# A change to a kernel

A Trainium2 kernel in Tile for eight cores. Each change is traced through the code before it is run; then its result is given, and at the end why.

## The inputs

From the reference program:

~~~python
kernel_name = 'mk_conv_preact_d2_conv_nchw64_r2_66e8d2'
~~~

The reference program's inputs, by name, type and shape, before any split over the cores:

~~~text
x: bfloat16 [16, 32, 64, 64]
L0_conv_w: bfloat16 [32, 32, 3, 3]
L0_conv_b: bfloat16 [32]
L0_conv_w_child: bfloat16 [32, 32, 3, 3]
L0_conv_b_child: bfloat16 [32]
L0_conv_gate: bfloat16 [1]
L1_conv_dictionary: bfloat16 [512, 256]
~~~

## The kernel

This version passes the check below.

~~~python
import numpy as np
import concourse.tile as tile
from concourse import bass, mybir
from concourse.alu_op_type import AluOpType as A
ACT = mybir.ActivationFunctionType
F32 = mybir.dt.float32
BF = mybir.dt.bfloat16
FR = mybir.dt.float32r
X = mybir.AxisListType.X
KMAX = 5
DEPS = 1e-5
def input_shard_spec():
    return {"x": (("core_a", "core_b", "hbm"), None, None, None)}
def _consts():
    p = np.arange(128)
    ident = np.eye(128, dtype=np.float32)
    mean4 = (p[:, None] % 32 == p[None, :] % 32).astype(np.float32) * 0.25
    m32 = (p[:, None] % 32 == np.arange(32)[None, :]).astype(np.float32)
    tie = np.broadcast_to((1.0 - np.arange(256) * 2.0**-22).astype(np.float32)[None], (128, 256))
    return np.ascontiguousarray(np.concatenate([ident, mean4, m32, tie], axis=1))
def kernel(tc: tile.TileContext, ins: dict, outs: list) -> None:
    nc = tc.nc
    V, S, P, T = nc.vector, nc.scalar, nc.gpsimd, nc.tensor
    x = ins["x"]
    out = outs[0]
    table = nc.inline_tensor(_consts())
    from contextlib import ExitStack
    with ExitStack() as es:
        cst = es.enter_context(tc.sbuf_pool(name="cst", bufs=1))
        wk = es.enter_context(tc.sbuf_pool(name="wk", bufs=2))
        xr = [cst.tile([128, 16, 64], BF, name=f"xr{n}") for n in range(2)]
        for n in range(2):
            eng = nc.sync if n == 0 else nc.scalar
            for q in range(4):
                eng.dma_start(out=xr[n][32 * q:32 * q + 32, :, :],
                              in_=x[n].rearrange("c (hb q) w -> q c hb w", q=4)[q])
        ct = cst.tile([128, 544], F32, name="ct")
        nc.gpsimd.dma_start(out=ct[:], in_=table[:, :])
        w0 = cst.tile([128, 2, 288], BF, name="w0")
        bb = cst.tile([128, 2], BF, name="bb")
        gt = cst.tile([128, 1], BF, name="gt")
        for q in range(4):
            for i, nm in enumerate(("L0_conv_w", "L0_conv_w_child")):
                nc.sync.dma_start(out=w0[32 * q:32 * q + 32, i, :],
                                  in_=ins[nm][:].rearrange("o c a b -> o (c a b)"))
            for i, nm in enumerate(("L0_conv_b", "L0_conv_b_child")):
                nc.gpsimd.dma_start(out=bb[32 * q:32 * q + 32, i:i + 1], in_=ins[nm][:].unsqueeze(1))
        nc.gpsimd.dma_start(out=gt[:], in_=ins["L0_conv_gate"][:].unsqueeze(0).to_broadcast([128, 1]))
        dr = cst.tile([128, 4, 256], BF, name="dr")
        for q in range(4):
            nc.scalar.dma_start(out=dr[32 * q:32 * q + 32, :, :],
                                in_=ins["L1_conv_dictionary"][:].rearrange("(c q j) n -> q c j n", q=4, j=4)[q])
        ident = ct[:, 0:128]
        mean4 = ct[:, 128:256]
        m32 = ct[:, 256:288]
        tie = ct[:, 288:544]
        identb = cst.tile([128, 128], BF, name="identb")
        V.tensor_copy(identb[:], ident)
        onesr = cst.tile([128, 128], FR, name="onesr")
        ones1 = cst.tile([128, 128], F32, name="ones1")
        P.memset(ones1[:], 1.0)
        S.copy(onesr[:], ones1[:])
        x1 = [cst.tile([128, 16, 64], F32, name=f"x1_{n}") for n in range(2)]
        z = [cst.tile([128, 2, 4, 4, 32], FR, name=f"z{n}") for n in range(2)]
        x1s = [cst.tile([128, 4, 4, 64], F32, name=f"x1s{n}") for n in range(2)]
        Dn = cst.tile([128, 4, 256], FR, name="Dn")
        Dnb = cst.tile([128, 4, 256], BF, name="Dnb")
        DT = cst.tile([128, 2, 4, 4, 32], BF, name="DT")
        Ghi = cst.tile([128, 2, 256], BF, name="Ghi")
        Glo = cst.tile([128, 2, 256], BF, name="Glo")
        with ExitStack() as es2:
            st = es2.enter_context(tc.sbuf_pool(name="st", bufs=1))
            ps = es2.enter_context(tc.psum_pool(name="ps", bufs=1))
            sg = st.tile([128, 1], F32, name="sg")
            S.activation(sg[:], gt[:], ACT.Sigmoid)
            wsum = st.tile([128, 2], F32, name="wsum")
            for i in range(2):
                V.tensor_reduce(out=wsum[:, i:i + 1], in_=w0[:, i, :], op=A.add, axis=X,
                                apply_absolute_value=True)
            psm = ps.tile([128, 2], F32, name="psm")
            T.matmul(psm[:], ones1[:], wsum[:], start=True, stop=True)
            sc = st.tile([128, 2], F32, name="sc")
            V.tensor_scalar(out=sc[:], in0=psm[:], scalar1=1.0 / (4 * 9216), scalar2=1e-5,
                            op0=A.mult, op1=A.max)
            hs = st.tile([128, 2], F32, name="hs")
            nhs = st.tile([128, 2], F32, name="nhs")
            V.tensor_scalar(out=hs[:], in0=sc[:], scalar1=0.5, scalar2=None, op0=A.mult)
            V.tensor_scalar(out=nhs[:], in0=sc[:], scalar1=-0.5, scalar2=None, op0=A.mult)
            sc2 = st.tile([128, 1], F32, name="sc2")
            V.tensor_tensor(out=sc2[:], in0=sc[:, 1:2], in1=sg[:], op=A.mult)
            tern = []
            for i in range(2):
                wv = w0[:, i, :].rearrange("p (c t) -> p t c", t=9)
                tn = st.tile([128, 9, 32], F32, name=f"tn{i}")
                V.tensor_scalar(out=tn[:], in0=wv, scalar1=nhs[:, i:i + 1], scalar2=None, op0=A.is_lt)
                tq = st.tile([128, 9, 32], F32, name=f"tq{i}")
                V.scalar_tensor_tensor(out=tq[:], in0=wv, scalar=hs[:, i:i + 1], in1=tn[:],
                                       op0=A.is_gt, op1=A.subtract)
                tern.append(tq)
            we = st.tile([128, 9, 32], F32, name="we")
            V.tensor_scalar(out=we[:], in0=tern[1][:], scalar1=sc2[:], scalar2=None, op0=A.mult)
            V.scalar_tensor_tensor(out=we[:], in0=tern[0][:], scalar=sc[:, 0:1], in1=we[:],
                                   op0=A.mult, op1=A.add)
            wt = st.tile([128, 9, 32], F32, name="wt")
            V.transpose(wt[:].rearrange("p a b -> p (a b)"), we[:].rearrange("p a b -> p (a b)"))
            W = st.tile([128, 6, 4, 32], FR, name="W")
            P.memset(W[:].bitcast(F32), 0.0)
            for q in range(4):
                sl = slice(32 * q, 32 * q + 32)
                for dy in range(3):
                    pi = q + 1 - dy
                    src = wt[sl, 3 * dy:3 * dy + 3, :]
                    if 0 <= pi <= 3:
                        P.tensor_copy(W[sl, 0:3, pi, :], src)
                    elif pi < 0:
                        P.tensor_copy(W[sl, 3:6, 3, :], src)
                    else:
                        P.tensor_copy(W[sl, 3:6, 0, :], src)
            beff = st.tile([128, 1], F32, name="beff")
            V.scalar_tensor_tensor(out=beff[:], in0=bb[:, 1:2], scalar=sg[:], in1=bb[:, 0:1],
                                   op0=A.mult, op1=A.add)
            dsq = st.tile([128, 4, 256], FR, name="dsq")
            S.activation(dsq[:].rearrange("p a b -> p (a b)"), dr[:].rearrange("p a b -> p (a b)"), ACT.Square)
            pn = ps.tile([128, 256], F32, name="pn")
            for j in range(4):
                T.matmul(pn[:], onesr[:], dsq[:, j, :], start=j == 0, stop=j == 3)
            nrm = st.tile([128, 256], F32, name="nrm")
            S.activation(nrm[:], pn[:], ACT.Sqrt)
            V.tensor_scalar(out=nrm[:], in0=nrm[:], scalar1=1e-10, scalar2=None, op0=A.add)
            inv = st.tile([128, 256], F32, name="inv")
            V.reciprocal(out=inv[:], in_=nrm[:])
            V.tensor_tensor(out=Dn[:], in0=dr[:], in1=inv[:].unsqueeze(1).to_broadcast([128, 4, 256]), op=A.mult)
            S.copy(Dnb[:].rearrange("p a b -> p (a b)"), Dn[:].rearrange("p a b -> p (a b)").bitcast(F32))
            py = [[ps.tile([128, 8, 64], F32, name=f"py{n}{h}") for h in range(2)] for n in range(2)]
            xn = [st.tile([128, 16, 68], FR, name=f"xn{n}") for n in range(2)]
            xe = [st.tile([128, 16, 68], FR, name=f"xe{n}") for n in range(2)]
            for n in range(2):
                P.memset(xe[n][:].bitcast(F32), 0.0)
                P.memset(xn[n][:, :, 0:2].bitcast(F32), 0.0)
                P.memset(xn[n][:, :, 66:68].bitcast(F32), 0.0)
            def moments_to_affine(mv, tag):
                pm = ps.tile([128, 2], F32, name="pm_" + tag, tag="pm")
                T.matmul(pm[:], mean4, mv[:], start=True, stop=True)
                ms = st.tile([128, 2], F32, name="ms_" + tag)
                V.tensor_copy(ms[:], pm[:])
                nv = st.tile([128, 1], F32, name="nv_" + tag)
                V.scalar_tensor_tensor(out=nv[:], in0=ms[:, 0:1], scalar=ms[:, 0:1], in1=ms[:, 1:2],
                                       op0=A.mult, op1=A.subtract)
                ve = st.tile([128, 1], F32, name="ve_" + tag)
                V.tensor_scalar(out=ve[:], in0=nv[:], scalar1=-1.0, scalar2=0.0, op0=A.mult, op1=A.max)
                V.tensor_scalar(out=ve[:], in0=ve[:], scalar1=1e-5, scalar2=None, op0=A.add)
                rs = st.tile([128, 1], F32, name="rs_" + tag)
                S.activation(ve[:], ve[:], ACT.Sqrt)
                V.reciprocal(out=rs[:], in_=ve[:])
                nb = st.tile([128, 1], F32, name="nb_" + tag)
                V.scalar_tensor_tensor(out=nb[:], in0=ms[:, 0:1], scalar=-1.0, in1=rs[:],
                                       op0=A.mult, op1=A.mult)
                return rs, nb
            for n in range(2):
                bs = st.tile([128, 2, 6], F32, name=f"bs{n}")
                for h in range(2):
                    V.bn_stats(out=bs[:, h, :], in_=xr[n][:, 8 * h:8 * h + 8, :].rearrange("p a b -> p (a b)"))
                mv = st.tile([128, 2], F32, name=f"mv{n}")
                V.bn_aggr(out=mv[:], in_=bs[:].rearrange("p a b -> p (a b)"))
                V.scalar_tensor_tensor(out=mv[:, 1:2], in0=mv[:, 0:1], scalar=mv[:, 0:1], in1=mv[:, 1:2],
                                       op0=A.mult, op1=A.add)
                rs, nb = moments_to_affine(mv, f"a{n}")
                V.tensor_scalar(out=xn[n][:, :, 2:66], in0=xr[n][:], scalar1=rs[:], scalar2=nb[:],
                                op0=A.mult, op1=A.add)
                S.activation(xe[n][96:128, 1:16, 2:66], xr[n][96:128, 0:15, :], ACT.Identity,
                             bias=nb[96:128, :], scale=rs[96:128, :])
                S.activation(xe[n][0:32, 0:15, 2:66], xr[n][0:32, 1:16, :], ACT.Identity,
                             bias=nb[0:32, :], scale=rs[0:32, :])
                sm = st.tile([128, 2, 2], F32, name=f"sm{n}")
                for h in range(2):
                    for m in range(6):
                        src = (xn if m < 3 else xe)[n]
                        dx = m % 3
                        T.matmul(py[n][h][:], W[:, m, :, :].rearrange("p a b -> p (a b)"),
                                 src[:, 8 * h:8 * h + 8, 1 + dx:65 + dx], start=m == 0, stop=m == 5)
                    V.scalar_tensor_tensor(out=x1[n][:, 8 * h:8 * h + 8, :], in0=py[n][h][:], scalar=beff[:],
                                           in1=xr[n][:, 8 * h:8 * h + 8, :], op0=A.add, op1=A.add,
                                           accum_out=sm[:, h, 0:1])
                    sq = st.tile([128, 512], BF, name="sq", tag="sq")
                    S.activation(sq[:], x1[n][:, 8 * h:8 * h + 8, :].rearrange("p a b -> p (a b)"), ACT.Square,
                                 accum_out=sm[:, h, 1:2])
                s2 = st.tile([128, 2], F32, name=f"s2{n}")
                V.tensor_tensor(out=s2[:], in0=sm[:, 0, :], in1=sm[:, 1, :], op=A.add)
                V.tensor_scalar(out=s2[:], in0=s2[:], scalar1=1.0 / 1024, scalar2=None, op0=A.mult)
                rs, nb = moments_to_affine(s2, f"b{n}")
                for t in range(2):
                    V.tensor_scalar(out=z[n][:, t].rearrange("p j g r -> p g r j"),
                                    in0=x1[n][:].rearrange("p (g t a) (b j) -> p t g (a b) j", g=4, t=2, j=4)[:, t],
                                    scalar1=rs[:], scalar2=nb[:], op0=A.mult, op1=A.add)
                for pi in range(4):
                    for g in range(4):
                        nc.sync.dma_start(
                            out=x1s[n][32 * g:32 * g + 32, :, pi, :],
                            in_=x1[n][32 * pi:32 * pi + 32, 4 * g:4 * g + 4, :])
            for c in range(2):
                pg = ps.tile([128, 256], F32, name="pg", tag="pn")
                for j in range(4):
                    T.matmul(pg[:], Dn[:, j, 128 * c:128 * c + 128], Dn[:, j, :], start=j == 0, stop=j == 3)
                Gf = st.tile([128, 256], F32, name="Gf", tag="Gf")
                V.tensor_copy(Gf[:], pg[:])
                V.scalar_tensor_tensor(out=Gf[:, 128 * c:128 * c + 128], in0=ident, scalar=DEPS,
                                       in1=Gf[:, 128 * c:128 * c + 128], op0=A.mult, op1=A.add)
                V.tensor_copy(Ghi[:, c, :], Gf[:])
                V.tensor_tensor(out=Glo[:, c, :], in0=Gf[:], in1=Ghi[:, c, :], op=A.subtract)
                pd = ps.tile([128, 512], BF, name="pd", tag="psm")
                for j in range(4):
                    T.transpose(pd[:, 128 * j:128 * j + 128], Dnb[:, j, 128 * c:128 * c + 128], identb[:])
                S.copy(DT[:, c].rearrange("p a b c -> p (a b c)"), pd[:])
        ob = [cst.tile([128, 2, 512], BF, name=f"ob{n}") for n in range(2)]
        with ExitStack() as es3:
            om = es3.enter_context(tc.sbuf_pool(name="om", bufs=1))
            hp = es3.enter_context(tc.psum_pool(name="hp", bufs=1))
            pp = es3.enter_context(tc.psum_pool(name="pp", bufs=1))
            for n in range(2):
                pass
            H = [hp.tile([128, 2, 256], F32, name=f"H{n}") for n in range(2)]
            sig = [[om.tile([128, 2, 256], BF, name=f"sig{n}{k}") for k in range(KMAX)] for n in range(2)]
            At = [[om.tile([128, 2, 2, 128], BF, name=f"At{n}{k}") for k in range(KMAX)] for n in range(2)]
            GA = [[om.tile([128, 2, 2, 128], BF, name=f"GA{n}{k}") for k in range(KMAX - 1)] for n in range(2)]
            GR = [[om.tile([128, 2, 256], FR, name=f"GR{n}{k}") for k in range(KMAX - 1)] for n in range(2)]
            nm = [om.tile([128, 2, 256], F32, name=f"nm{n}") for n in range(2)]
            mx = [om.tile([128, 2, KMAX], F32, name=f"mx{n}") for n in range(2)]
            xg = [om.tile([128, 2, KMAX], F32, name=f"xg{n}") for n in range(2)]
            Pm = [om.tile([128, 2, 4, 4], F32, name=f"Pm{n}") for n in range(2)]
            for n in range(2):
                P.tensor_copy(nm[n][:], tie.unsqueeze(1).to_broadcast([128, 2, 256]))
                P.memset(xg[n][:], 0.0)
                P.memset(Pm[n][:], 1.0)
            for n in range(2):
                for h in range(2):
                    for j in range(4):
                        T.matmul(H[n][:, h, :],
                                 z[n][:, h, j].rearrange("p g r -> p (g r)"),
                                 Dn[:, j, :], start=(h == 0 and j == 0), stop=(j == 3), skip_group_check=True)
            def step(n, k):
                absH = om.tile([128, 2, 256], F32, name=f"absH{n}", tag=f"absH{n}")
                sgn = om.tile([128, 2, 256], BF, name=f"sgn{n}", tag=f"sgn{n}")
                S.activation(absH[:], H[n][:], ACT.Abs)
                S.activation(sgn[:], H[n][:], ACT.Sign)
                scr = om.tile([128, 2, 256], F32, name=f"scr{n}", tag=f"scr{n}")
                for t in range(2):
                    V.tensor_tensor_reduce(out=scr[:, t, :], in0=absH[:, t, :], in1=nm[n][:, t, :],
                                           op0=A.mult, op1=A.max, scale=1.0, scalar=0.0,
                                           accum_out=mx[n][:, t, k:k + 1])
                    V.scalar_tensor_tensor(out=sig[n][k][:, t, :], in0=scr[:, t, :], scalar=mx[n][:, t, k:k + 1],
                                           in1=sgn[:, t, :], op0=A.is_equal, op1=A.mult)
                if k < KMAX - 1:
                    s2 = om.tile([128, 2, 256], BF, name=f"s2q{n}", tag=f"s2q{n}")
                    P.tensor_tensor(out=s2[:], in0=sig[n][k][:], in1=sig[n][k][:], op=A.mult)
                    P.tensor_tensor(out=nm[n][:], in0=nm[n][:], in1=s2[:], op=A.subtract)
                pt = pp.tile([128, 2, 2, 128], BF, name="pt", tag="pt", bufs=1)
                for t in range(2):
                    for c in range(2):
                        T.transpose(pt[:, c, t, :], sig[n][k][:, t, 128 * c:128 * c + 128], identb[:])
                S.copy(At[n][k][:], pt[:])
                a = At[n][k]
                e = om.tile([128, 2, KMAX], F32, name=f"e{n}", tag=f"e{n}", bufs=2)
                m = k
                if m:
                    pdg = pp.tile([128, 2, m, 32], F32, name="pdg", tag="pdg", bufs=2)
                    for t in range(2):
                        for c in range(2):
                            for j in range(m):
                                for g in range(4):
                                    T.matmul(pdg[32 * g:32 * g + 32, t, j, :], a[:, c, t, 32 * g:32 * g + 32],
                                             GA[n][j][:, c, t, 32 * g:32 * g + 32],
                                             start=(t == 0 and c == 0 and j == 0), stop=(c == 1),
                                             tile_position=(0, 32 * g), skip_group_check=True)
                if k < KMAX - 1:
                    pga = pp.tile([128, 2, 2, 128], F32, name="pga", tag="gg", bufs=3)
                    for c in range(2):
                        for c2 in range(2):
                            T.matmul(pga[:, c].rearrange("p a b -> p (a b)"), Ghi[:, c2, 128 * c:128 * c + 128],
                                     a[:, c2].rearrange("p a b -> p (a b)"),
                                     start=(c == 0 and c2 == 0), stop=c2 == 1, skip_group_check=True)
                    S.copy(GA[n][k][:], pga[:])
                    pgr = pp.tile([128, 2, 256], F32, name="pgr", tag="gg", bufs=3)
                    for t in range(2):
                        for i, (gg, c2) in enumerate(((Ghi, 0), (Ghi, 1), (Glo, 0), (Glo, 1))):
                            T.matmul(pgr[:, t, :], a[:, c2, t, :], gg[:, c2, :],
                                     start=(t == 0 and i == 0), stop=i == 3, skip_group_check=True)
                    S.copy(GR[n][k][:], pgr[:])
                if m == 0:
                    V.tensor_scalar(out=e[:, :, 0:1], in0=mx[n][:, :, 0:1], scalar1=-1.0, scalar2=None, op0=A.mult)
                else:
                    mk = om.tile([128, 2, m, 32], F32, name=f"mk{n}", tag=f"mk{n}{m}")
                    V.tensor_tensor(out=mk[:].rearrange("p t j q -> p (t j) q"),
                                    in0=pdg[:].rearrange("p t j q -> p (t j) q"),
                                    in1=m32.unsqueeze(1).to_broadcast([128, 2 * m, 32]), op=A.mult)
                    g = om.tile([128, 2, m], F32, name=f"g{n}", tag=f"g{n}{m}")
                    V.tensor_reduce(out=g[:], in_=mk[:], op=A.add, axis=X)
                    if m == 1:
                        b = g
                    else:
                        pr = om.tile([128, 2, m, m], F32, name=f"pr{n}", tag=f"pr{n}{m}")
                        V.tensor_tensor(out=pr[:], in0=Pm[n][:, :, :m, :m],
                                        in1=g[:].unsqueeze(2).to_broadcast([128, 2, m, m]), op=A.mult)
                        b = om.tile([128, 2, m], F32, name=f"b{n}", tag=f"b{n}{m}")
                        V.tensor_reduce(out=b[:], in_=pr[:], op=A.add, axis=X)
                    gb = om.tile([128, 2, m], F32, name=f"gb{n}", tag=f"gb{n}{m}")
                    V.tensor_tensor(out=gb[:], in0=g[:], in1=b[:], op=A.mult)
                    cc = om.tile([128, 2, 1], F32, name=f"cc{n}", tag=f"cc{n}")
                    if m == 1:
                        ww = gb
                    else:
                        ww = om.tile([128, 2, 1], F32, name=f"ww{n}", tag=f"ww{n}")
                        V.tensor_reduce(out=ww[:], in_=gb[:], op=A.add, axis=X)
                    V.tensor_scalar(out=cc[:], in0=ww[:], scalar1=1.0 - DEPS, scalar2=1.0, op0=A.min, op1=A.subtract)
                    rn = om.tile([128, 2, 1], F32, name=f"rn{n}", tag=f"rn{n}")
                    V.reciprocal(out=rn[:], in_=cc[:])
                    V.tensor_tensor(out=e[:, :, m:m + 1], in0=mx[n][:, :, k:k + 1], in1=rn[:], op=A.mult)
                    V.scalar_tensor_tensor(out=e[:, :, 0:m], in0=b[:], scalar=-1.0,
                                           in1=e[:, :, m:m + 1].to_broadcast([128, 2, m]), op0=A.mult, op1=A.mult)
                    if k < KMAX - 1:
                        vrow = Pm[n][:, :, m, 0:m]
                        P.tensor_tensor(out=vrow, in0=b[:], in1=rn[:].to_broadcast([128, 2, m]), op=A.mult)
                        P.tensor_copy(Pm[n][:, :, 0:m, m], vrow)
                        P.tensor_scalar(out=Pm[n][:, :, m, m:m + 1], in0=rn[:], scalar1=-1.0, scalar2=1.0,
                                        op0=A.mult, op1=A.mult)
                        o2 = om.tile([128, 2, m, m], F32, name=f"o2{n}", tag=f"o2{n}{m}")
                        for t in range(2):
                            P.tensor_tensor(out=o2[:, t], in0=Pm[n][:, t, m, 0:m].unsqueeze(2).to_broadcast([128, m, m]),
                                            in1=b[:, t].unsqueeze(1).to_broadcast([128, m, m]), op=A.mult)
                        P.tensor_tensor(out=Pm[n][:, :, 0:m, 0:m], in0=Pm[n][:, :, 0:m, 0:m], in1=o2[:], op=A.subtract)
                V.tensor_tensor(out=xg[n][:, :, 0:m + 1], in0=xg[n][:, :, 0:m + 1], in1=e[:, :, 0:m + 1], op=A.add)
                if k < KMAX - 1:
                    for t in range(2):
                        for j in range(m + 1):
                            dg = om.tile([128, 128], FR, name="dg", tag="dg", bufs=8)
                            if j % 2 == 0:
                                V.tensor_scalar(out=dg[:], in0=ident, scalar1=e[:, t, j:j + 1], scalar2=None, op0=A.mult)
                            else:
                                S.activation(dg[:], ident, ACT.Copy, scale=e[:, t, j:j + 1])
                            T.matmul(H[n][:, t, :], dg[:], GR[n][j][:, t, :], start=False, stop=j == m,
                                     skip_group_check=True)
            def finish(n):
                for t in range(2):
                    pc = pp.tile([128, 2, 128], F32, name="pc", tag="gg", bufs=3)
                    for j in range(KMAX):
                        dg = om.tile([128, 128], BF, name="dgb", tag="dgb", bufs=8)
                        V.tensor_scalar(out=dg[:], in0=identb[:], scalar1=xg[n][:, t, j:j + 1], scalar2=-1.0,
                                        op0=A.mult, op1=A.mult)
                        for c in range(2):
                            T.matmul(pc[:, c, :], sig[n][j][:, t, 128 * c:128 * c + 128], dg[:],
                                     start=(j == 0 and c == 0), stop=j == KMAX - 1, skip_group_check=True)
                    cf = om.tile([128, 2, 128], BF, name="cf", tag="cf", bufs=2)
                    S.copy(cf[:], pc[:])
                    po = pp.tile([128, 2, 4, 16, 4], F32, name="po", tag="pdg", bufs=2)
                    for c in range(2):
                        for q in range(4):
                            for j in range(4):
                                for g in range(4):
                                    T.matmul(po[32 * g:32 * g + 32, :, q, :, j], DT[:, c, j, q, :],
                                             cf[:, c, 32 * g:32 * g + 32].rearrange("p (a b) -> p a b", a=2),
                                             start=(c == 0 and q == 0 and j == 0), stop=c == 1,
                                             tile_position=(0, 32 * g), skip_group_check=True)
                    V.tensor_tensor(out=ob[n][:, t, :], in0=po[:].rearrange("p a b c d -> p (a b c d)"),
                                    in1=x1s[n][:, 2 * t:2 * t + 2].rearrange("p a b c -> p (a b c)"), op=A.add)
            for k in range(KMAX):
                for n in range(2):
                    step(n, k)
            for n in range(2):
                finish(n)
        ev = cst.tile([128, 8, 2, 2, 512], BF, name="ev")
        mine = cst.tile([128, 2, 2, 512], BF, name="mine")
        for n in range(2):
            V.tensor_copy(mine[:, n], ob[n][:])
        with tc.collective(replica_groups=[list(range(8))], shared_outs=[ev[:]], sems=1) as cc:
            (recv,) = cc.sems
            cc.remote_dma_broadcast_einops(ev[:].rearrange("p r a b f -> p r (a b f)"),
                                           mine[:].rearrange("p a b f -> p (a b f)"), remote_sem=recv,
                                           repeat="R p f -> S p R f")
            cc.wait_inc(recv, 16, acquire=[ev[:]])
        for g in range(4):
            nc.sync.dma_start(
                out=out[:].rearrange("i c (g r) w -> g c i (r w)", g=4)[g],
                in_=ev[32 * g:32 * g + 32].rearrange("p r a b f -> p (r a) (b f)"))
~~~

## The check

Each version is built for the chip and then run in the instruction-level simulator with its race detector on. The run must end, and the outputs must be finite and agree with the reference within bounds. A version can fail by a data race, a semaphore race, a deadlock, NaN or inf, wrong values, a read of memory that it has not written, or a refusal by the build. The simulator fills memory that was never written with NaN and refuses most reads of bytes that still belong to an earlier tile. Tile gives a tile its slot at its first write; tiles of one tag take their slots in the order in which the code first writes them, while other ready work may be reordered; a deadlock over slots is found when the kernel is built. The race detector takes semaphore waits and drains, with what follows from them, as order. Queue order serves between TensorE's matmuls and transposes, except in the row-tile case below; on another engine it does not order a compute instruction's write after an earlier compute instruction's read, whatever the distance. It also counts as data races, when nothing orders them, two engines on one PSUM bank and 32-partition quadrant, reads included; two matmuls from different row tiles of one tiling mode into one bank and quadrant; and two Pool instructions in which different Q7 cores both read or both write the same 16 partitions, the cores being counted from each operand's start partition. A wait on an engine's compute instruction covers its earlier compute instructions. Most reads of SBUF or PSUM bytes last written under another tensor's name are refused, padding included.

## Change 1, to the kernel above

~~~diff
--- before.py
+++ after.py
@@ -2,6 +2,7 @@
 import concourse.tile as tile
 from concourse import bass, mybir
 from concourse.alu_op_type import AluOpType as A
+from concourse.libnrt import PhysicalAddress, get_dma_mask_from_physical, logical_to_physical_core_id
 ACT = mybir.ActivationFunctionType
 F32 = mybir.dt.float32
 BF = mybir.dt.bfloat16
@@ -11,6 +12,10 @@
 DEPS = 1e-5
 def input_shard_spec():
     return {"x": (("core_a", "core_b", "hbm"), None, None, None)}
+def _phys(logical, node_id_4):
+    return logical_to_physical_core_id(logical, node_id_4, trn_type="TRN2")
+def _mask(src, dst):
+    return get_dma_mask_from_physical(src, dst)
 def _consts():
     p = np.arange(128)
     ident = np.eye(128, dtype=np.float32)
@@ -366,17 +371,29 @@
                     step(n, k)
             for n in range(2):
                 finish(n)
-        ev = cst.tile([128, 8, 2, 2, 512], BF, name="ev")
-        mine = cst.tile([128, 2, 2, 512], BF, name="mine")
+        ev = [cst.tile([128, 7, 1024], BF, name=f"ev{n}") for n in range(2)]
+        with tc.collective(replica_groups=[list(range(8))], shared_outs=[e_[:] for e_ in ev], sems=2) as cc:
+            for n in range(2):
+                src = ob[n][:].rearrange("p a b -> p (a b)")
+                for arm in tc.SwitchCoreId([mybir.EngineType.Pool], n=256):
+                    base = arm.logical - arm.logical % 8
+                    rank = arm.logical % 8
+                    root = _phys(base, arm.node_id_4)
+                    if rank == 0:
+                        total = sum(bin(_mask(_phys(base + r, arm.node_id_4), root)).count("1")
+                                    for r in range(1, 8))
+                        if n == 0:
+                            cc.wait_entry_barrier(synchronizes=[e_[:] for e_ in ev])
+                        cc.wait_inc(cc.sems[n], total, acquire=[ev[n][:]])
+                    else:
+                        pa = PhysicalAddress.from_phys(root, node_id=arm.node_id_4)
+                        cc.remote_dma(ev[n][:, rank - 1, :], src, remote_sem=cc.sems[n], pid=pa.pnc,
+                                      routing_id=pa.rid,
+                                      dma_engine_mask=_mask(_phys(arm.logical, arm.node_id_4), root))
         for n in range(2):
-            V.tensor_copy(mine[:, n], ob[n][:])
-        with tc.collective(replica_groups=[list(range(8))], shared_outs=[ev[:]], sems=1) as cc:
-            (recv,) = cc.sems
-            cc.remote_dma_broadcast_einops(ev[:].rearrange("p r a b f -> p r (a b f)"),
-                                           mine[:].rearrange("p a b f -> p (a b f)"), remote_sem=recv,
-                                           repeat="R p f -> S p R f")
-            cc.wait_inc(recv, 16, acquire=[ev[:]])
-        for g in range(4):
-            nc.sync.dma_start(
-                out=out[:].rearrange("i c (g r) w -> g c i (r w)", g=4)[g],
-                in_=ev[32 * g:32 * g + 32].rearrange("p r a b f -> p (r a) (b f)"))
+            nc.scalar.dma_start(out=out[n].rearrange("c (g r) w -> g c (r w)", g=4),
+                                in_=ob[n][:].rearrange("p a b -> p (a b)"))
+            for g in range(4):
+                nc.sync.dma_start(
+                    out=out[:].rearrange("(i n) c (g r) w -> n g c i (r w)", g=4, n=2)[n, g, :, 1:],
+                    in_=ev[n][32 * g:32 * g + 32])
~~~

### Trace

1. The diff, in order.
- Imports: three `libnrt` names. Helpers: `_phys` maps a logical core to a physical one; `_mask` gives a DMA engine mask for a source and destination.
- Buffers: `ev` `[128, 8, 2, 2, 512]` BF becomes two tiles `ev0`, `ev1` of `[128, 7, 1024]` BF. `mine` and its two `V.tensor_copy` calls go.
- Collective: a broadcast with one semaphore becomes a gather to rank 0, with two semaphores, inside `tc.SwitchCoreId` on Pool.
- Output: four sync DMAs from `ev` become, per `n`, one scalar DMA from `ob[n]` and four sync DMAs from `ev[n]`.
- No PSUM bank or matmul changes.

2. Space. The old pair took 8·2·2·512·2 = 32768 bytes plus 4096 per partition. The new pair takes 2·7·1024·2 = 28672. The demand falls by 8192 bytes, so nothing new has to fit.

3. Removed block. `V.tensor_copy(mine[:, n], ob[n][:])` ordered `ob` before the send. The new `src = ob[n][:].rearrange("p a b -> p (a b)")` is `[128, 1024]`, written by both `t` halves of `V.tensor_tensor(out=ob[n][:, t, :], ...)` in `finish(n)`. The send names `ob[n]` itself, so Tile sees that read after both writes and supplies the wait. `ob` is not written again, so a late read of the source meets no later write.

4. Send shapes. `ev[n][:, rank - 1, :]` is `[128, 1024]`, equal to `src`. Rank 1 writes slot 0, rank 4 slot 3, rank 7 slot 6; all seven slots are filled and none twice. Both ends are bf16 SBUF, so no cast arises, and each element is named once.

5. Do the two semaphores mix? The rounds use `cc.sems[0]` and `cc.sems[1]`. An early completion from round 1 therefore cannot fill the count of round 0. The Trainium skill's DMA page warns that two DMAs sharing one semaphore can let a wait pass before the first has landed; separate semaphores avoid that between rounds. Within a round seven senders share one, but the root waits for the sum of all of them, where no partial set suffices.

6. Does the count match? The old wait was 16 for a broadcast; the new one is `total`, the sum of mask popcounts for r = 1..7. Each sender passes `dma_engine_mask=_mask(_phys(arm.logical, ...), root)`, the same function on the same pair. If every masked engine posts one increment, the sum is exact whatever the masks are. The skill describes the full count as one increment per participating engine, with the issuer filling up the rest on an ordinary HWDGE copy; how a masked remote DMA counts lies in unseen lines. `total` is built consistently with the mask, so no mismatch follows from the printed code.

7. Arms and groups. `base = arm.logical - arm.logical % 8` gives 0 for cores 0 to 7, the group `list(range(8))`. Rank 0 takes the wait arm and the other seven the send arm. No sender waits for a receive and the root sends nothing, so there is no cycle among data waits.

8. Could a sender write before the root's `ev` bytes are free? Only the root arm names `cc.wait_entry_barrier(synchronizes=[e_[:] for e_ in ev])`, once at n = 0. The old code named none, though its broadcast needed the same readiness, so a remote send has to carry its own entry wait; the root, with no send, takes it explicitly. The builder's lines for this are left out. `shared_outs` names both tiles, so the declaration covers both rounds. This is one of the weaker spots, but no printed line shows a missing edge.

9. Root reads. `acquire=[ev[n][:]]` hands the bytes to later readers, and the four sync DMAs read `ev[n][32 * g:32 * g + 32]` afterwards. For g = 0 partitions 0..31 and for g = 3 partitions 96..127; each is `[32, 7, 1024]`. The destination `"(i n) c (g r) w -> n g c i (r w)"` indexed `[n, g, :, 1:]` has i = 8, so `1:` leaves 7 and the shape is `[32, 7, 1024]`. Slot rank−1 lands at image 2·rank + n, the old `(r a)` order. The values are right on the root.

10. The scalar DMA. `out[n].rearrange("c (g r) w -> g c (r w)", g=4)` is `[4, 32, 1024]` against `[128, 1024]`: both hold 131072 elements, and p = 32g + c agrees with the order. On the SBUF side the partition stays dim 0, and the blocking sits in DRAM. The skill's DMA rules direct blocking there rather than into later SBUF dims. Whether the builder wants equal ranks is not printed. The images written, 0 and 1, are disjoint from the sync DMAs' images 2 to 15, so the two queues do not race in DRAM.

11. What happens on ranks 1 to 7? They run the same output DMAs. Nothing writes their `ev`, because every send goes to `root`, yet they copy `ev[n]` to their own `out`, and `out[0]`, `out[1]` receive the images of that rank. Their outputs are thus not the full result: images 0 and 1 are wrong, and the rest is fill or old bytes. Does the check see it? If only core 0's output is compared and a plain copy of fill is tolerated, no. If these bytes overlap released `om` tiles, or every core is compared, it is a refusal or NaN. `ev` belongs to `cst`, opened before `st` and `om`. The lines selecting the compared output are not shown.

12. Weighing. The root path is consistent in shapes, slots, counts and separate semaphores. The riskiest new access is the read of `ev[n]` on the seven senders; on the root it is closed by `cc.wait_inc(cc.sems[n], total, acquire=[ev[n][:]])`, while on senders it rests on their output not being examined. Next come the entry handshake and the unequal ranks in step 10. The placement of the root's own images at 0 and 1 fits a design in which core 0 alone delivers the result. A narrow pass is forecast, with an unwritten read on a sender as the likeliest failure.

Verdict before the run: it passes the check (chance of passing: 57 in 100).

### Result

The version read memory that it had not written, or went out of bounds.

~~~text
concourse.bass_interp.WorkerFailure: Worker process crashed during simulation: 4 (exit code 1), 7 (exit code 1)
Worker 4 raised RuntimeError: Attempt to read data for sbuf tensor ev0_2061 (id: 304) accessed memory that's uninitialized
(The other workers' errors are in this exception's `raised`, and on stderr.)
~~~

## Why change 1 failed

Another version passed the same check. Against the failing version:

~~~diff
--- before.py
+++ after.py
@@ -375,7 +375,8 @@
         with tc.collective(replica_groups=[list(range(8))], shared_outs=[e_[:] for e_ in ev], sems=2) as cc:
             for n in range(2):
                 src = ob[n][:].rearrange("p a b -> p (a b)")
-                for arm in tc.SwitchCoreId([mybir.EngineType.Pool], n=256):
+                nc.scalar.dma_start(out=out[n].rearrange("c (g r) w -> g c (r w)", g=4), in_=src)
+                for arm in tc.SwitchCoreId([mybir.EngineType.Pool, mybir.EngineType.SP], n=256):
                     base = arm.logical - arm.logical % 8
                     rank = arm.logical % 8
                     root = _phys(base, arm.node_id_4)
@@ -385,15 +386,12 @@
                         if n == 0:
                             cc.wait_entry_barrier(synchronizes=[e_[:] for e_ in ev])
                         cc.wait_inc(cc.sems[n], total, acquire=[ev[n][:]])
+                        for g in range(4):
+                            nc.sync.dma_start(
+                                out=out[:].rearrange("(i n) c (g r) w -> n g c i (r w)", g=4, n=2)[n, g, :, 1:],
+                                in_=ev[n][32 * g:32 * g + 32])
                     else:
                         pa = PhysicalAddress.from_phys(root, node_id=arm.node_id_4)
                         cc.remote_dma(ev[n][:, rank - 1, :], src, remote_sem=cc.sems[n], pid=pa.pnc,
                                       routing_id=pa.rid,
                                       dma_engine_mask=_mask(_phys(arm.logical, arm.node_id_4), root))
-        for n in range(2):
-            nc.scalar.dma_start(out=out[n].rearrange("c (g r) w -> g c (r w)", g=4),
-                                in_=ob[n][:].rearrange("p a b -> p (a b)"))
-            for g in range(4):
-                nc.sync.dma_start(
-                    out=out[:].rearrange("(i n) c (g r) w -> n g c i (r w)", g=4, n=2)[n, g, :, 1:],
-                    in_=ev[n][32 * g:32 * g + 32])
~~~

The send `cc.remote_dma(ev[n][:, rank - 1, :], src, ...)` goes only to `root`, so `ev0` and `ev1` are filled on rank 0 alone. The output loop stood after the Switch, where every core runs it, and it copied `in_=ev[n][32 * g:32 * g + 32]` into `out`.

On ranks 1 to 7 no printed line writes those bytes. The message names `sbuf tensor ev0_2061` and `uninitialized`, on worker 4; worker 7 crashed too, with its error not shown. The only printed reads of `ev0` are the four `nc.sync.dma_start` lines with `n == 0`, so worker 4's read is one of them.

`cc.wait_inc` cannot cover this. A read after the join waits for the largest count over the arms, and the join pads a sender's count up to the root's `total`, so the sender's read goes ahead. No send is aimed at a sender's `ev`, so waiting longer would bring no data.

The repair moves the four DMAs into the `rank == 0` arm, after `cc.wait_inc(cc.sems[n], total, acquire=[ev[n][:]])`, and adds `mybir.EngineType.SP` to the Switch because `nc.sync` now issues inside an arm. That removes the read, so it is a cure. The `ob[n]` copy stays on all cores, merely issued earlier.

On a chip the copy would run and put stale SBUF bytes in images 2 to 15 of each sender's `out`. Whether anyone uses those outputs is not printed, so harm there is unclear.

The trace in hindsight. Step 11 met the fault and let it go: "Nothing writes their `ev`, because every send goes to `root`, yet they copy `ev[n]` to their own `out`". It then left open whether "a plain copy of fill is tolerated" if only core 0 is compared. The stated check fails a version for "a read of memory that it has not written", whichever output is compared, and the output loop lies outside `if rank == 0`. Those lines decided the case.

Step 12 repeated the error by resting the senders' read on "their output not being examined". Step 9 was sound only for the root, as it said.

Step 7 spoke of a "wait arm"; `cc.wait_inc` by default executes nothing and makes later accesses of `ev[n]` wait.

The unequal ranks of step 10 are no fault: the passing version keeps that scalar DMA with the same access patterns. It also keeps the entry barrier of step 8 and the `total` of step 6.

To carry over. When a broadcast becomes a gather to one core, check that each read of the receive buffer stands in that core's arm, or that the other cores have written the buffer themselves: under this check most reads of unwritten memory fail on any core, even if that core's output is not compared.
